# A change to a kernel

A Trainium2 kernel in raw Bass. Each change is traced through the code before it is run; then its result is given, and at the end why.

## The inputs

The reference program's inputs, by name, type and shape:

~~~text
L0_attn_x: float32 [16, 256, 128]
L0_attn_W_kv: float32 [128, 32]
L0_attn_g_kv: float32 [32]
L0_attn_W_kdec: float32 [32, 128]
L0_attn_W_vdec: float32 [32, 128]
L0_attn_W_q: float32 [128, 64]
L0_attn_W_qdec: float32 [64, 128]
L0_attn_W_krope: float32 [128, 512]
L0_attn_W_qrope: float32 [64, 512]
L0_attn_W_o: float32 [128, 128]
L0_ffn_router_w: float32 [128, 8]
L0_ffn_router_b: float32 [8]
L0_ffn_routed_w1: float32 [8, 128, 64]
L0_ffn_routed_w3: float32 [8, 128, 64]
L0_ffn_routed_w2: float32 [8, 64, 128]
L0_ffn_shared_w1: float32 [2, 128, 64]
L0_ffn_shared_w3: float32 [2, 128, 64]
L0_ffn_shared_w2: float32 [2, 64, 128]
L1_attn_Wq: float32 [128, 128]
L1_attn_Wk: float32 [128, 128]
L1_attn_Wv: float32 [128, 128]
L1_attn_Wo: float32 [128, 128]
L1_attn_rel_emb: float32 [32, 16]
L1_ffn_gate_w: float32 [8, 128]
L1_ffn_gate_b: float32 [8]
L1_ffn_w1: float32 [8, 512, 128]
L1_ffn_b1: float32 [8, 512]
L1_ffn_w2: float32 [8, 128, 512]
L1_ffn_b2: float32 [8, 128]
L2_attn_Wq: float32 [128, 256]
L2_attn_Wk: float32 [128, 256]
L2_attn_Wv: float32 [128, 256]
L2_attn_Wo: float32 [256, 128]
L2_ffn_gamma_light: float32 [128]
L2_ffn_wq_light: float32 [128, 512]
L2_ffn_wkv_light: float32 [128, 1024]
L2_ffn_wo_light: float32 [512, 128]
L2_ffn_q_routing_token: float32 [128]
L2_ffn_kv_routing_token: float32 [128]
L2_ffn_gamma_heavy: float32 [128]
L2_ffn_wq_heavy: float32 [128, 512]
L2_ffn_wkv_heavy: float32 [1024, 128]
L2_ffn_wo_heavy: float32 [512, 128]
L3_attn_Wqkv_w: float32 [3072, 128]
L3_attn_Wqkv_b: float32 [3072]
L3_attn_Wo_w: float32 [128, 1024]
L3_attn_Wo_b: float32 [128]
L3_attn_ghost: float32 [16]
L3_ffn_index_b: int32 [256]
L3_ffn_index_t: int32 [256]
L3_ffn_sw1: float32 [64, 128]
L3_ffn_sb1: float32 [64]
L3_ffn_sw2: float32 [64, 128]
L3_ffn_sb2: float32 [64]
L3_ffn_sw3: float32 [128, 64]
L3_ffn_sb3: float32 [128]
L3_ffn_s_ln_g: float32 [64]
L3_ffn_s_ln_b: float32 [64]
L3_ffn_sg_w: float32 [1, 128]
L3_ffn_sg_b: float32 [1]
L3_ffn_eg_w: float32 [8, 128]
L3_ffn_eg_b: float32 [8]
L3_ffn_exp_bias: float32 [8]
L3_ffn_ew1: float32 [8, 64, 128]
L3_ffn_eb1: float32 [8, 64]
L3_ffn_ew2: float32 [8, 64, 128]
L3_ffn_eb2: float32 [8, 64]
L3_ffn_ew3: float32 [8, 128, 64]
L3_ffn_eb3: float32 [8, 128]
L3_ffn_sel_ln_g: float32 [64]
L3_ffn_sel_ln_b: float32 [64]
~~~

## The kernel

This version passes the check below. Parts that the changes do not touch are left out, as marked.

~~~python
import math
from contextlib import ExitStack
import numpy as np
import concourse.bass as bass
from concourse import mybir
ALU = mybir.AluOpType
ACT = mybir.ActivationFunctionType
AX = mybir.AxisListType
F32 = mybir.dt.float32
U32 = mybir.dt.uint32
P = 128
BATCH, SEQ, DM = 16, 256, 128
TILES = BATCH * SEQ // P
# ... lines 14 to 16 left out
CREDIT = 1
BANK = 512
W_COLS = (5760, 8944)
def rope_tables(dim, heads_rows, content, scale, through=1.0):
# ... lines 21 to 25 left out
    one = np.concatenate([np.full((content, SEQ), through, np.float32), c], 0)
    two = np.concatenate([np.zeros((content, SEQ), np.float32), s], 0)
# ... lines 28 to 71 left out
    at, out, resident, staged = 0, {}, [], {}
# ... lines 73 to 81 left out
class Core:
    def __init__(self, nc, ctx, dram):
        self.nc, self.dram = nc, dram
        self.at, table, _ = shape_constants()
        self.X = ctx.enter_context(nc.sbuf_tensor("X", [P, TILES, DM], F32))
        self.XT = ctx.enter_context(nc.sbuf_tensor("XT", [P, (BATCH + 2) * SEQ], F32))
        self.cst = ctx.enter_context(nc.sbuf_tensor("cst", [P, table.shape[1]], F32))
        self.mv = ctx.enter_context(nc.sbuf_tensor("mv", [P, TILES, 2], F32))
        self.rstd = ctx.enter_context(nc.sbuf_tensor("rstd", [P, TILES], F32))
        self.W = [ctx.enter_context(nc.sbuf_tensor(f"W{i}", [P, W_COLS[i]], F32)) for i in range(2)]
        self.bank = [ctx.enter_context(nc.psum_tensor(f"bank{i}", [P, BANK], F32)) for i in range(8)]
        self.weights_in = [ctx.enter_context(nc.semaphore(f"weights_in{k}")) for k in range(8)]
        self.carried = ctx.enter_context(nc.semaphore("carried"))
        self.consts_in = ctx.enter_context(nc.semaphore("consts_in"))
    def const(self, name, rows=P):
        if name in STAGED:
            return weight(self, STAGED[name], name)[0:rows, :]
        a, n = self.at[name]
        return self.cst[0:rows, a:a + n]
def place_weights(items, region_cols):
    at, out = 0, {}
    for name, rows, cols in items:
        out[name] = (rows, at, cols)
        at += cols
# ... lines 106 to 112 stand in the diff
        ("l1_wv", 128, 128), ("l1_rel", 32, 16), ("l1_wo", 128, 256), ("rope8q", 128, 512), ("rope8k", 128, 512), ("bucket", 128, 383),
        ("future", 128, 383)],
# ... lines 115 to 130 left out
LAYOUT = {k: place_weights(v, W_COLS[k % 2]) for k, v in WEIGHTS.items()}
def weight(core, k, name):
    rows, at, cols = LAYOUT[k][name]
    return core.W[k % 2][0:rows, at:at + cols]
def load_weights(core, eng, k):
    for name, rows, cols in WEIGHTS[k]:
# ... lines 137 to 141 left out
        eng.dma_start(weight(core, k, name), src).then_inc(core.weights_in[k], 16)
# ... lines 143 to 162 left out
def normalize_stage(core, ctx, n, into=None, beside=None, next_weights=(), follow=None):
    nc, X, XT = core.nc, core.X, core.XT
    G = 4
    GROUPS = TILES // G
# ... lines 167 to 248 left out
class Epilogue:
    def __init__(self, wo):
        self.wo = wo
    def alloc(self, sb, B):
        pass
    def dve(self, dve, core, B, S, i, e, xt, y):
        dve.tensor_tensor(xt, y, xt, ALU.add).then_inc(S["residual"], 1)
def bias_setup_stage(core, ctx, bias):
# ... lines 257 to 262 left out
    with ExitStack() as mem:
        mem.callback(retire, core, credited)
        rows = mem.enter_context(nc.sbuf_tensor("bias_rows_sb", [16, 383], F32))
# ... lines 266 to 283 left out
        def _(sp):
            give_credit(sp, credited)
            sp.wait_ge(rows_out, 1 + CREDIT)
            sp.dma_start(scratch, rows[:, :]).then_inc(rows_stored, 16)
# ... lines 288 to 291 left out
        def _(act):
            for g in range(8):
                act.wait_ge(flip_mm, g + 1 + CREDIT)
                act.activation(bias[:, 2 * g:2 * g + 2, :].rearrange("p h c -> p (h c)"), core.bank[g % 2][:, :],
                               ACT.Copy).then_inc(flip_out, 1)
def opening_stage(core, ctx, F, rkv, next_weights=()):
    nc, X, XT, bank = core.nc, core.X, core.XT, core.bank
    G = 4
    GROUPS = TILES // G
# ... lines 301 to 303 left out
    with ExitStack() as mem:
        mem.callback(retire, core, credited)
        sb = lambda s, shape: mem.enter_context(nc.sbuf_tensor(f"open_{s}", shape, F32))
# ... lines 307 to 309 left out
        fold_in, gained, folded, folded_out = sem("fold_in"), sem("gained"), sem("folded"), sem("folded_out")
        turned, copied, latents, squared, summed = sem("turned"), sem("copied"), sem("latents"), sem("squared"), sem("summed")
# ... lines 312 to 319 stand in the diff
        ident = core.const("ident")
        block = mem.enter_context(nc.Block())
        @block.sync
        def _(sp):
            give_credit(sp, credited)
            sp.dma_start(core.cst[:, :], core.dram["consts"]).then_inc(core.consts_in, 16)
            for name in EARLY[0]:
                sp.dma_start(weight(core, 0, name), core.dram[name]).then_inc(fold_in, 16)
            x = core.dram["x"].rearrange("(t p) d -> p t d", p=P)
            for k in range(LOADS):
                part = slice(k * TILES // LOADS, (k + 1) * TILES // LOADS)
                sp.dma_start(X[:, part, :], x[:, part, :]).then_inc(x_loaded[k], 16)
            for k in next_weights:
                load_weights(core, sp, k)
# ... lines 334 to 342 stand in the diff
            pe.wait_ge(core.consts_in, 16)
            def multiply(h):
# ... lines 345 to 349 left out
            def sums(h):
                pe.wait_ge(squared, h + 1 + CREDIT)
                for k in range(4):
                    mm = pe.matmul(bank[2][:, 16 * h + 4 * k:16 * h + 4 * k + 4], squares[:, h, k * P:(k + 1) * P], means,
                                   start=True, stop=True)
# ... lines 355 to 362 stand in the diff
                if g == GROUPS // 2:
                    multiply(0)
                if g == GROUPS - 2:
# ... lines 366 to 369 left out
        def _(act):
            nc.scalar.preload_act_table_set("sqrt_and_others")
            for g in range(GROUPS):
                act.wait_ge(turned, g + 1 + CREDIT)
                act.activation(XT[:, g * BANK:(g + 1) * BANK], bank[g][:, :], ACT.Copy).then_inc(copied, 1)
                if g in (GROUPS // 2 + 1, GROUPS - 1):
                    h = g // (GROUPS - 1)
# ... lines 377 to 379 left out
            act.activation(std[:, :], rkv[:, 0:TILES], ACT.Sqrt).then_inc(std_ready, 1)
        @block.vector
        def _(dve):
            dve.wait_ge(credited[-1], CREDIT)
            dve.memset(XT[:, TOK:], 0.0)
            dve.memset(rkv[:, TILES:], 0.0)
            dve.wait_ge(fold_in, 16 * len(EARLY[0]) + CREDIT)
# ... lines 387 to 397 stand in the diff
            dve.tensor_scalar(rkv[:, 0:TILES].rearrange("p (h c k) -> p h c k", h=2, c=4),
                              bank[2][:, 0:TILES].rearrange("p (h k c) -> p h c k", h=2, k=4), 1e-6, None, ALU.add
                              ).then_inc(mean_ready, 1)
            dve.wait_ge(std_ready, 1 + CREDIT)
            dve.reciprocal(rkv[:, 0:TILES], std[:, :])
class Narrow:
    H = 16
    def __init__(self, dv, per, early, late, place, column, late_first=False):
        self.dv, self.per, self.place, self.column = dv, per, place, column
        self.blocks = self.H // (4 * per)
        self.cols = self.blocks * P
        early, late = [(0, heads, P) for heads in early], [(1, heads, SEQ) for heads in late]
        self.units = late + early if late_first else early + late
        self.late_first = late_first
        self.quads = len(self.units) // 4
        self.second = len(late if late_first else early) // 4
        self.at = {}
        for qt in range(2):
            order = [h for t, heads, kw in self.units if t == qt for h in heads]
            for n, h in enumerate(order):
                self.at[qt, h] = n
        self.slot = {}
        for h in range(self.H):
            block, group, k = column(h)
            self.slot[h] = (block * 4 + group) * per + k
# ... lines 423 to 427 left out
    def runs(self, u):
        qt, heads, kw = self.units[u]
        out = []
        for n, h in enumerate(heads):
            r0, rows, c, x = self.place(h)
# ... lines 433 to 440 left out
L0_HEADS = Narrow(
# ... lines 442 to 461 left out
    return sorted(range(hd.H), key=lambda h: hd.slot[h])
# ... lines 463 to 472 left out
def narrow_stage(core, ctx, n, hd, steps, epilogue, next_weights=(), head_bias=False, weights_of=None):
    nc, X, XT = core.nc, core.X, core.XT
    wk = n if weights_of is None else weights_of
    H, units, blocks, cols, per = hd.H, hd.units, hd.blocks, hd.cols, hd.per
    NQ = hd.quads
# ... lines 478 to 484 left out
    sb = lambda s, shape, dt=F32: mem.enter_context(nc.sbuf_tensor(f"a{n}_{s}", shape, dt))
    with mem:
        mem.callback(retire, core, credited)
        sbank, tbank, O, PRE = core.bank[0:4], core.bank[4:6], core.bank[6], core.bank[7]
        lanes = steps.lanes
        y_bank, d_bank = (0, 1) if lanes == 1 else (3, 1)
        YB, DB = sbank[y_bank], sbank[d_bank]
        LANE = [PRE, sbank[0]]
        FIRST = [PRE, O, tbank[0], tbank[1]]
        B = {}
        B["xs"] = [sb(f"xs{i}", [P, SEQ]) for i in range(2)]
# ... lines 496 to 503 left out
        on = sb("on", [P, cols])
        B["bias"] = sb("bias", [P, H, SEQ]) if head_bias else None
        S = {}
# ... lines 507 to 519 left out
        NS = steps.count
# ... lines 521 to 570 left out
        def _(pe):
            pe.wait_ge(core.weights_in[wk], loaded_count(wk))
            def scores(i, s):
                b, q = divmod(s, NQ)
                steps.wait_q_and_k(pe, S, 2 * i + b, q)
                if q == 0:
                    if isinstance(i, int) and i == 0 and s == 0:
                        pe.wait_ge(S["step_out0"], NS // lanes + CREDIT)
                pe.wait_ge(S["masked"], total(i, 2 * U, 4 * s) + CREDIT)
                if lanes == 2:
                    pe.wait_ge(S["step_out1"], total(i, NS, b * NS // 2 + NS // 2 + q * NS // NQ // 2) + CREDIT)
# ... lines 582 to 584 left out
                if steps.content:
                    for j in range(4):
                        qt, heads, kw = units[4 * q + j]
                        r0, rows, c, x = hd.place(heads[0])
# ... lines 589 to 591 left out
                for j, col, heads in [r for four in zip(*work, strict=True) for r in four]:
                    qt, all_heads, kw = units[4 * q + j]
                    r0, rows, c, x = hd.place(heads[0])
# ... lines 595 to 610 left out
            def values(i, s):
# ... lines 612 to 615 left out
                if q == 0:
                    per_lane = NS // lanes
                    pe.wait_ge(S[steps.out_of(NS - 1)], total(i, 2 * per_lane, (s // NQ + 1) * per_lane) + CREDIT)
# ... lines 619 to 631 left out
            def masks_done(i, s, j):
                pe.wait_ge(S["masked"], total(i, 2 * U, 4 * s + j + 1 if in_loop(i) else 0) + CREDIT)
# ... lines 634 to 648 left out
            def repeat_turn(i, s, e):
                masks_done(i, s, r_bank(e))
                pe.wait_ge(S["repeated"], 4 * i + e + 1 + CREDIT)
                pe.wait_ge(S["normed"], 4 * i + e + CREDIT)
                for k in range(blocks):
                    mm = pe.transpose(sbank[r_bank(e)][:, k * P:(k + 1) * P], rx[:, k * P:(k + 1) * P], ident)
# ... lines 655 to 669 stand in the diff
                for j in steps_at(s, place):
                    step(i, s // NQ + 1, j)
# ... lines 672 to 703 left out
        def _(dve):
# ... lines 705 to 731 left out
            def norm(i, e):
                dve.wait_ge(S["rep_turned"], 4 * i + e + 1 + CREDIT)
                dve.wait_ge(S["projected"], 4 * i + e + CREDIT)
                dve.tensor_tensor(on[:, :], osb[e % 2][:, :], sbank[r_bank(e)][:, 0:cols], ALU.mult).then_inc(S["normed"], 1)
# ... lines 736 to 755 left out
            def step(i, b, j, first=False):
                seq = 2 * i + b
                if steps.engine[j] == "dve":
                    dve.wait_ge(S["step_mm"], seq * NS + j + 1 + CREDIT)
# ... lines 760 to 879 left out
        def _(pool):
            def copy_x(i, b):
                seq = 2 * i + b
                pool.wait_ge(S["step_mm"], total(i, 2 * NS, (b - 1) * NS) + CREDIT)
                carry_waits(core, pool)
                steps.copy_x(pool, core, B, S, b % 2, seq)
                pool.tensor_copy(B["xs"][b % 2][:, :], XT[:, bass.ds(seq * SEQ, SEQ)]).then_inc(S["x_copied"], 1)
# ... lines 887 to 896 left out
            def repeat(i, e):
# ... lines 898 to 901 left out
                dst = bass.AP(whole.tensor, whole.offset, [list(whole.ap[0]), [32, 4 * blocks], [hd.dv, per], [1, hd.dv]])
                src = rden[:, :].rearrange("p (g k) -> p g k", k=per).unsqueeze(3).to_broadcast([P, 4 * blocks, per, hd.dv])
                pool.tensor_copy(dst, src).then_inc(S["repeated"], 1)
# ... lines 905 to 927 left out
class NarrowSteps:
    roped = False
    ropes = 0
    content = False
    lanes = 1
# ... lines 933 to 943 left out
    def count(self):
        return len(self.kinds)
    def out_of(self, j):
# ... lines 947 to 952 stand in the diff
        return pool.tensor_tensor(dst, src.to_broadcast([rows, n, SEQ]), mask.unsqueeze(2).to_broadcast([rows, n, SEQ]),
                                  ALU.mult)
class RotaryNarrow(NarrowSteps):
    roped = True
    ropes = 2
    def __init__(self, stage, hd):
        self.kinds = ["q", "k", "v"]
        self.engine = ["dve"] * 3
        self.stage, self.hd = stage, hd
# ... lines 962 to 964 left out
        B["kx"] = [sb(f"kx{i}", [P, 4, SEQ]) for i in range(2)]
        B["tt"] = [sb(f"tt{i}", [P, 2, SEQ]) for i in range(2)]
    def wait_q_and_k(self, pe, S, seq, q):
# ... lines 968 to 970 left out
        pe.wait_ge(S["rope_added"], 2 * (seq + 1) + CREDIT)
    def pe(self, pe, core, B, S, PRE, j, b, seq):
        w = lambda s: weight(core, self.stage, s)
        if self.kinds[j] in "qk":
            k = self.kinds[j]
            pe.matmul(PRE[:, 0:SEQ], w(f"l1_w{k}"), B["xs"][b][:, :], start=True, stop=True)
            return pe.matmul(PRE[:, SEQ:2 * SEQ], w(f"l1_w{k}rot"), B["xs"][b][:, :], start=True, stop=True)
        for t in range(2):
            mm = pe.matmul(PRE[:, t * P:(t + 1) * P], B["xs"][b][:, t * P:(t + 1) * P], w("l1_wv"), start=True, stop=True)
        return mm
    def dve(self, dve, core, B, S, PRE, j, b, seq):
        if self.kinds[j] in "qk":
            table = core.const("rope8" + self.kinds[j])
            return dve.tensor_tensor(B["tt"][j % 2][:, :, :].rearrange("p a b -> p (a b)"), PRE[:, :], table, ALU.mult)
        return dve.tensor_copy(own_columns(self.hd, B["v"][b], 0, 2),
                               PRE[:, 0:2 * P].rearrange("p (g k d) -> p g k d", k=self.hd.per, d=self.hd.dv))
    def pool(self, pool, core, B, S, j, b, seq):
        kind = self.kinds[j]
        if kind == "v":
            return
        pool.wait_ge(S[self.out_of(j)], self.nth_out(seq, j) + CREDIT)
        dst = B["q"][b] if kind == "q" else B["k"]
        tt = B["tt"][j % 2]
        if kind == "k":
            pool.wait_ge(S["k_ready"], seq + CREDIT)
        pool.tensor_tensor(dst[:, 0, :], tt[:, 0, :], tt[:, 1, :], ALU.add).then_inc(S["rope_added"], 1)
        if kind == "k":
            pool.wait_ge(S["rope_added"], 2 * seq + 2 + CREDIT)
            self.spread(pool, core, B["kx"][b][:, :, :], B["k"][:, 0:1, :], core.const("heads8"), P, 4
                        ).then_inc(S["k_ready"], 1)
class PlainNarrow(NarrowSteps):
    def __init__(self, stage, hd):
        self.kinds = ["q", "k", "v"]
        self.engine = ["act", "act", "dve"]
        self.stage, self.hd = stage, hd
# ... lines 1006 to 1008 left out
        B["kx"] = [sb(f"kx{i}", [P, 4, SEQ]) for i in range(2)]
    def wait_q_and_k(self, pe, S, seq, q):
# ... lines 1011 to 1013 left out
        pe.wait_ge(S[self.out_of(1)], self.nth_out(seq, 1) + CREDIT)
# ... lines 1015 to 1017 left out
    def pe(self, pe, core, B, S, PRE, j, b, seq):
        kind = self.kinds[j]
        w = weight(core, self.stage, "l2_w" + kind)
        for c in range(2):
            part = PRE[:, c * SEQ:(c + 1) * SEQ]
            if kind == "v":
                mm = pe.matmul(part, B["xs"][b][:, c * P:(c + 1) * P], w, start=True, stop=True)
            else:
                mm = pe.matmul(part, w[:, c * P:(c + 1) * P], B["xs"][b][:, :], start=True, stop=True)
        return mm
    def act(self, act, core, B, S, PRE, j, b, seq):
        q = self.kinds[j] == "q"
        dst = B["q"][b] if q else B["k"]
        return act.activation(dst[:, :, :].rearrange("p c t -> p (c t)"), PRE[:, :], ACT.Copy,
                              scale=-1.0 / math.sqrt(8.0) if q else 1.0)
    def dve(self, dve, core, B, S, PRE, j, b, seq):
        return dve.tensor_copy(own_columns(self.hd, B["v"][b], 0, 2), PRE[:, :].rearrange("p (g k d) -> p g k d", k=1, d=16))
    def pool(self, pool, core, B, S, j, b, seq):
        if self.kinds[j] != "k":
            return
        pool.wait_ge(S[self.out_of(j)], self.nth_out(seq, j) + CREDIT)
        for c in range(2):
            ins = self.spread(pool, core, B["kx"][b][:, 2 * c:2 * c + 2, :], B["k"][:, c:c + 1, :], core.const("heads16"), P, 2)
        ins.then_inc(S["k_ready"], 1)
class LatentNarrow(NarrowSteps):
    roped = True
# ... lines 1044 to 1053 stand in the diff
        B["qc"] = [sb(f"qc{i}", [P, SEQ]) for i in range(2)]
        B["kc"] = [sb(f"kc{i}", [P, 4, SEQ]) for i in range(2)]
# ... lines 1056 to 1062 stand in the diff
    def copy_x(self, pool, core, B, S, b, seq):
        two = [P, 2, P]
        pool.tensor_tensor(B["rms_diagonal"][b][:, :, :], over(core.const("ident"), two, 1),
                           over(self.rkv[:, bass.ds(seq * 2, 2)], two, 2), ALU.mult).then_inc(S["diagonal"], 1)
# ... lines 1067 to 1121 stand in the diff
def l2_attention(core, ctx, next_weights=()):
    narrow_stage(core, ctx, 4, L2_HEADS, PlainNarrow(4, L2_HEADS), Epilogue(weight(core, 4, "l2_wo")),
                 next_weights=next_weights)
def l0_attention(core, ctx, first_weights=(), next_weights=()):
# ... lines 1126 to 1134 stand in the diff
def group_moments(dve, core, B, G, sems):
    stats, aggregated, kept = sems
# ... lines 1137 to 1153 left out
class TokenProducts:
    BANKS = ((0, 2), (1, 3))
    def __init__(self, core, w):
        self.core, self.w = core, w
    def alloc(self, sb, sem):
        self.rows = sb("rows", [P, 2, BANK])
        self.rows_mm, self.rows_out, self.products = sem("rows_mm"), sem("rows_out"), sem("products")
    def multiply(self, pe, h):
        bank = self.core.bank[self.BANKS[h][0]]
# ... lines 1163 to 1166 left out
    def copy_out(self, act, h):
        act.wait_ge(self.rows_mm, h + 1 + CREDIT)
        act.activation(self.rows[:, h, :], self.core.bank[self.BANKS[h][0]][:, :], ACT.Copy).then_inc(self.rows_out, 1)
# ... lines 1170 to 1177 left out
class Gates:
    def __init__(self, core, stage, w, b):
        self.core, self.stage, self.w, self.b = core, stage, weight(core, stage, w), weight(core, stage, b)
        self.products = TokenProducts(core, self.w)
    def alloc(self, sb, sem):
        self.lg, self.eq, self.one, self.two, self.rest = [sb(s, SHE) for s in ("lg", "eq", "one", "two", "rest")]
# ... lines 1184 to 1202 left out
class L0Gates(Gates):
    def __init__(self, core, rows, rows_stored):
        super().__init__(core, 1, "l0_rw", "l0_rb")
        self.rows, self.rows_stored = rows, rows_stored
# ... lines 1207 to 1216 left out
    def pe(self, pe):
        pe.wait_ge(self.ready, 1 + CREDIT)
        for h in range(2):
            mm = pe.transpose(self.core.bank[1][:, h * P:(h + 1) * P], flat(self.gates)[:, h * P:(h + 1) * P],
                              self.core.const("ident"))
        mm.then_inc(self.turned, 1)
# ... lines 1223 to 1245 left out
class L1Gates(Gates):
    def __init__(self, core, moved, R, x_sorted, blanked, scattered):
        super().__init__(core, 3, "l1_gw", "l1_gb")
        self.moved, self.R, self.x_sorted, self.blanked, self.scattered = moved, R, x_sorted, blanked, scattered
    def alloc(self, sb, sem):
        super().alloc(sb, sem)
        self.ex, self.sc, self.win, self.gate, self.sums, self.pos, self.full = [
            sb(s, SHE) for s in ("ex", "sc", "win", "gate", "sums", "pos", "full")]
        self.tiles, self.start, self.shift = [sb(s, [P, 8]) for s in ("tiles", "start", "shift")]
# ... lines 1255 to 1257 left out
    def const(self, name):
        return weight(self.core, 3, name)
    def sync(self, sp):
        pass
    def pe(self, pe):
        pe.wait_ge(self.ready, 1 + CREDIT)
        pe.matmul(self.core.bank[1][:, 0:TILES * 8], self.const("l1_upto"), flat(self.win), start=True, stop=True)
        pe.matmul(self.core.bank[2][:, 0:TILES * 8], self.const("l1_ones"), flat(self.win), start=True, stop=True
                  ).then_inc(self.counted, 1)
# ... lines 1267 to 1282 left out
        lg, sc, one, two, win, pos = self.lg, self.sc, self.one, self.two, self.win, self.pos
# ... lines 1284 to 1324 left out
def l0_ffn(core, ctx, first_weights=(), next_weights=()):
# ... lines 1326 to 1328 left out
    with ExitStack() as mem:
# ... lines 1330 to 1332 left out
        normalize_stage(core, ctx, 1, next_weights=first_weights, follow=L0Gates(core, gate_rows, rows_stored))
        mem.callback(retire, core, credited)
        sb = lambda s, shape, dt=F32: mem.enter_context(nc.sbuf_tensor(f"f0_{s}", shape, dt))
# ... lines 1336 to 1340 left out
        B = {"stat": sb("stat", [P, 4, 6]), "mv": sb("mv", [P, 4, 2])}
# ... lines 1342 to 1346 left out
        bank = core.bank
# ... lines 1348 to 1399 left out
        def _(dve):
            with dve.Fori(0, 4) as i:
                for g in range(2):
                    for p in range(PAIRS):
# ... lines 1404 to 1406 left out
                        dst = prod[u % 2][:, :] if p < 4 else hid[g][:, p, :]
# ... lines 1408 to 1423 left out
def l1_ffn(core, ctx, next_weights=(), later_weights=()):
    nc, X, XT = core.nc, core.X, core.XT
    NT = SORTED
    GROUPS = NT // 4
    ROWS = NT * P
    x_sorted = nc.dram_tensor("x_sorted", (ROWS, ROW), F32, kind="Internal").ap()
    y_rows = nc.dram_tensor("y_rows", (TOK + ROWS, DM), F32, kind="Internal").ap()
    with ExitStack() as outer:
# ... lines 1432 to 1436 left out
        R = {"expert": osb("expert", [P, NT], mybir.dt.int32), "place": osb("place", [P, TILES], U32)}
# ... lines 1438 to 1442 left out
        normalize_stage(core, ctx, 3, next_weights=next_weights, into=moved, beside=blank,
                        follow=L1Gates(core, moved, R, x_sorted, blanked, scattered))
        credited = []
        sem = lambda s: new_sem(core, ctx, f"f1_{s}", credited)
        with ExitStack() as mem:
# ... lines 1448 to 1480 left out
            def _(sp):
# ... lines 1482 to 1484 left out
                def load(G):
                    rows = x_sorted[G * BANK:(G + 1) * BANK, :].rearrange("(t p) d -> p t d", p=P)
# ... lines 1487 to 1503 left out
                for g in range(TILES // 4):
                    rows = y_rows[g * BANK:(g + 1) * BANK, :].rearrange("(t p) d -> p t d", p=P)
# ... lines 1506 to 1621 left out
SELT = NSEL // P
def l3_ffn(core, ctx):
# ... lines 1624 to 1627 left out
    ROWS = HF + 1 + 8
    w = lambda s: weight(core, 7, s)
    ident, bank = core.const("ident"), core.bank
# ... lines 1631 to 1634 left out
        sb = lambda s, shape, dt=F32: mem.enter_context(nc.sbuf_tensor(f"f3_{s}", shape, dt))
# ... lines 1636 to 1641 left out
        folded = sb("folded", [ROWS, P])
# ... lines 1643 to 1647 left out
        NS = TILES + 2 * SELT
# ... lines 1649 to 1678 left out
        tiles = lambda g: slice(G4 * g, G4 * g + G4)
# ... lines 1680 to 1861 left out
                ins = dve.tensor_copy(num[:, k, SELT:C], w(name + "row").bitcast(mybir.dt.int32))
# ... lines 1863 to 1973 left out
NQ = 128
DESCENTS = 50
class Wide:
    def __init__(self, H, quads, parts, ends, ring, causal=False, queries=SEQ):
        self.H, self.quads, self.parts, self.ends, self.ring = H, quads, parts, ends, ring
        self.causal, self.queries = causal, queries
        self.chunks = H // 2
        self.places = 1 + max(place for quad in parts for _, _, place in quad)
# ... lines 1982 to 1997 left out
def wide_stage(core, ctx, n, hd, steps, epilogue, moments=True, next_weights=(), ghost=None, weights_of=None, beside=None):
    nc, X, XT = core.nc, core.X, core.XT
    wk = n if weights_of is None else weights_of
    NQ, NE = len(hd.quads), len(hd.ends)
    NB = hd.ring
    ROUNDS = BATCH // NB
    R, E = NB * NQ, NB * NE
    NS = steps.count
    halves = [(q, units, e, place) for q, quad in enumerate(hd.parts) for units, e, place in quad]
    NH = len(halves)
    before = [sum(len(quad) for quad in hd.parts[:q]) for q in range(NQ + 1)]
# ... lines 2009 to 2014 left out
    sb = lambda s, shape, dt=F32: mem.enter_context(nc.sbuf_tensor(f"a{n}_{s}", shape, dt))
# ... lines 2016 to 2018 left out
        FIRST = [sbank[2], sbank[3], obank[0], obank[1]]
        B = {}
        B["xs"] = [sb(f"xs{i}", [P, SEQ]) for i in range(2)]
# ... lines 2022 to 2028 left out
        on = [sb(f"on{i}", [P, hd.places * BANK]) for i in range(2)]
        zero = None if hd.causal else sb("zero", [P, SEQ])
        S = {}
# ... lines 2032 to 2036 left out
        tiles = 2 // NE
# ... lines 2038 to 2143 left out
            def masks_done(i, s, j):
                pe.wait_ge(S["masked"], total(i, 4 * R, 4 * s + j + 1 if in_loop(i) else 0) + CREDIT)
# ... lines 2146 to 2409 left out
                pool.tensor_copy(B["xs"][b % 2][:, :], XT[:, bass.ds(seq * SEQ, SEQ)]).then_inc(S["x_copied"], 1)
# ... lines 2411 to 2447 left out
    def __init__(self, stage, names, H, scale, biases=None, value_scale=None):
        self.stage, self.names, self.H, self.scale, self.biases, self.value_scale = stage, names, H, scale, biases, value_scale
        n = H // 4
        self.kinds = ["q"] * n + ["k"] * n + ["v"] * n
        self.engine = ["act"] * (2 * n) + ["dve"] * n
# ... lines 2453 to 2467 left out
    def out_of(self, j):
        return f"step_out{j % 2}"
    def nth_out(self, seq, j):
        return seq * (self.count // 2) + j // 2 + 1
    def nth(self, j):
        return j - self.kinds.index(self.kinds[j])
    def pe(self, pe, core, B, S, bank, j, b, seq):
        kind, r, xs = self.kinds[j], self.nth(j), B["xs"][b % 2]
        w = weight(core, self.stage, self.names["qkv".index(kind)])
        if kind == "v":
            t, part = divmod(r, self.H // 8)
            return pe.matmul(bank[:, :], xs[:, t * P:(t + 1) * P], w[:, part * BANK:(part + 1) * BANK], start=True, stop=True)
        for c in range(2):
            a = (2 * r + c) * P
            mm = pe.matmul(bank[:, c * SEQ:(c + 1) * SEQ], w[:, a:a + P], xs[:, :], start=True, stop=True)
        return mm
    def act(self, act, core, B, S, bank, j, b, seq):
        r, q = self.nth(j), self.kinds[j] == "q"
        dst = B["q" if q else "k"][b % 2]
# ... lines 2487 to 2498 left out
        dst = v[:, t, part * BANK:(part + 1) * BANK]
# ... lines 2500 to 2505 left out
class SelectedSteps(WideSteps):
    def __init__(self, stage, names, H, scale, value_scale, normed, rank):
        super().__init__(stage, names, H, scale, value_scale=value_scale)
        self.kinds = ["g", "q"] + ["k"] * 2 + ["v"] * 2
        self.engine = ["act"] * 4 + ["dve"] * 2
        self.normed, self.rank = normed, rank
# ... lines 2512 to 2524 left out
    def pe(self, pe, core, B, S, bank, j, b, seq):
        kind = self.kinds[j]
        if kind == "g":
            pe.wait_ge(S["onehot"], seq + 1 + CREDIT)
            for t in range(2):
                pe.transpose(bank[:, t * P:(t + 1) * P], B["onehot"][b % 2][:, t, :], core.const("ident"))
            for t in range(2):
                mm = pe.matmul(bank[:, 2 * P:3 * P], B["xtok"][b % 2][:, t, :],
                               B["onehot"][b % 2][:, t, :], start=(t == 0), stop=(t == 1))
            return mm
        if kind == "q":
            pe.wait_ge(S[self.out_of(0)], self.nth_out(seq, 0) + CREDIT)
            w = weight(core, self.stage, self.names[0])
            for c in range(4):
                mm = pe.matmul(bank[:, c * P:(c + 1) * P], w[:, c * P:(c + 1) * P], B["picked"][b % 4][:, 2 * P:3 * P],
                               start=True, stop=True)
            return mm
        return super().pe(pe, core, B, S, bank, j, b, seq)
# ... lines 2543 to 2549 left out
class WideEpilogue:
    scatters = False
    copies = ("act", "dve", "act", "dve")
    def __init__(self, wo, bo=None):
        self.wo, self.bo = wo, bo
# ... lines 2555 to 2571 left out
class UnitEpilogue(WideEpilogue):
    def __init__(self, wo, unit, factors):
        super().__init__(wo)
        self.unit, self.factors = unit, factors
# ... lines 2576 to 2578 left out
class ScatterEpilogue(WideEpilogue):
    scatters = True
    def __init__(self, wo, factors):
        super().__init__(wo)
        self.factors = factors
# ... lines 2584 to 2609 left out
def l3_attention(core, ctx, next_weights=()):
    steps = WideSteps(6, ("l3_wq", "l3_wk", "l3_wv"), 16, -1.0 / 8.0, biases=("l3_bq", "l3_bk", "l3_bv"))
    wide_stage(core, ctx, 6, L3_WIDE, steps, WideEpilogue(weight(core, 6, "l3_wo"), weight(core, 6, "l3_bo")),
               next_weights=next_weights, ghost="l3_ghost")
class Descent:
    PLACES = 4
    def __init__(self, core, mem):
        sb = lambda s, cols: mem.enter_context(core.nc.sbuf_tensor(f"d_{s}", [2 * BATCH, cols], F32))
        self.s, self.t, self.junk = sb("s", SEQ), sb("t", SEQ), sb("junk", SEQ)
        self.smax, self.na, self.nm, self.S, self.L = [sb(n, 1) for n in ("smax", "na", "nm", "S", "L")]
        self.logk = core.const("logk", 2 * BATCH)
        assert 4 * self.PLACES * (BATCH // 4 - 1) + 1 == DESCENTS - 1
# ... lines 2622 to 2647 left out
def routing_start(core, ctx, D, unit, length, next_weights=()):
    nc, X, XT, bank = core.nc, core.X, core.XT, core.bank
    G = 4
    GROUPS = TILES // G
    R = 2 * BATCH
# ... lines 2653 to 2657 left out
        sb = lambda s, shape: mem.enter_context(nc.sbuf_tensor(f"rs_{s}", shape, F32))
# ... lines 2659 to 2759 left out
def routing_finish(core, ctx, D, VS, SQ, rank, unit):
    nc, bank = core.nc, core.bank
    R = 2 * BATCH
# ... lines 2763 to 2766 left out
    with ExitStack() as mem:
        mem.callback(retire, core, credited)
        sb = lambda s, shape, dt=F32: mem.enter_context(nc.sbuf_tensor(f"r_{s}", shape, dt))
        sc, u, sel, ones, picked, place, row = [sb(n, [R, SEQ]) for n in (
            "sc", "u", "sel", "ones", "picked", "place", "row")]
# ... lines 2772 to 2805 left out
        def _(act):
# ... lines 2807 to 2813 left out
            act.activation(VS[:, 0:BATCH, :], by_row[:, BATCH:R, :], ACT.Copy).then_inc(turned_out, 1)
        @block.vector
        def _(dve):
# ... lines 2817 to 2838 left out
            dve.tensor_scalar(chosen[:, :], rank[:, 0:TILES], float(NQ), None, ALU.is_lt).then_inc(chosen_out, 1)
# ... lines 2840 to 2842 left out
def l2_ffn(core, ctx, first_weights=(), next_weights=()):
    with ExitStack() as mem:
        sb = lambda s, shape: mem.enter_context(core.nc.sbuf_tensor(s, shape, F32))
        VS, SQ = sb("VS", [P, BATCH + 1, 2]), sb("SQ", [P, TILES])
        unit, rank, length = sb("unit", [P, TILES + 4, DM]), sb("rank", [P, TILES + 4]), sb("length", [P, TILES])
# ... lines 2848 to 2878 left out
def half_swapped(a, H, d):
    return a.reshape(a.shape[0], H, 2, d // 2)[:, :, ::-1].reshape(a.shape)
# ... lines 2881 to 2883 left out
    return np.pad(w, ((0, 0), (0, 32 - w.shape[1])))
def lay_out(v):
# ... lines 2886 to 2896 stand in the diff
    for k in "13":
        w = np.concatenate([v[f"L0_ffn_routed_w{k}"], v[f"L0_ffn_shared_w{k}"]], 0)
        o[f"l0_w{k}"] = w.transpose(1, 0, 2).reshape(P, 640)
    o["l0_w2"] = chunked(np.concatenate([v["L0_ffn_routed_w2"], v["L0_ffn_shared_w2"]], 0).reshape(640, P))
    for k in "qk":
        o[f"l1_w{k}"] = v[f"L1_attn_W{k}"]
        o[f"l1_w{k}rot"] = half_swapped(v[f"L1_attn_W{k}"], 16, 8)
    o["l1_wv"], o["l1_rel"] = in_value_order(L1_HEADS, v["L1_attn_Wv"]), v["L1_attn_rel_emb"]
    o["l1_wo"] = in_output_rows(L1_HEADS, v["L1_attn_Wo"])
    o["l1_gw"], o["l1_gb"] = column_group(v["L1_ffn_gate_w"].T), v["L1_ffn_gate_b"].reshape(1, 8)
# ... lines 2907 to 2947 left out
    fold = np.eye(73, dtype=np.float32)
# ... lines 2949 to 2964 left out
def kernel(**inputs):
# ... lines 2966 to 2974 left out
    for name, a in arrays.items():
        a = np.ascontiguousarray(a)
        given["in_" + name] = a
        dram[name] = nc.dram_tensor("in_" + name, a.shape, mybir.dt.from_np(a.dtype), kind="ExternalInput").ap()
    dram["out"] = nc.dram_tensor("out_x", (TOK, DM), F32, kind="ExternalOutput").ap()
# ... lines 2980 to 2982 left out
~~~

## The check

Each version is built for the chip and then run in the instruction-level simulator with its race detector on. The run must end, and the outputs must be finite and agree with the reference within bounds. A version can fail by a data race, a semaphore race, a deadlock, NaN or inf, wrong values, a read of memory that it has not written, or a refusal by the build. The simulator fills memory that was never written with NaN and refuses most reads of bytes that still belong to an earlier tile.

## Change 1, to the kernel above

~~~diff
--- before.py
+++ after.py
@@ -106,7 +106,7 @@
     assert at <= region_cols, (at, region_cols)
     return out
 WEIGHTS = {
-    0: [("l0_kv", 128, 36), ("l0_fold", 64, 1665), ("l0_wkrope", 128, 512), ("l0_wkrot", 128, 512),
+    0: [("l0_kv", 128, 36), ("l0_fold", 64, 641), ("l0_wqq", 128, 128), ("l0_wqr", 128, 512), ("l0_wkrope", 128, 512), ("l0_wkrot", 128, 512),
         ("l0_wo", 128, 256), ("rope32q", 128, 512), ("rope32k", 128, 512), ("ones", 128, 128)],
     1: [("l0_rw", 128, 32), ("l0_rb", 128, 8), ("l0_w1", 128, 640), ("l0_w3", 128, 640), ("l0_w2", 128, 640)],
     2: [("l1_wq", 128, 128), ("l1_wqrot", 128, 128), ("l1_wk", 128, 128), ("l1_wkrot", 128, 128),
@@ -312,8 +312,8 @@
         mean_ready, std_ready = sem("mean_ready"), sem("std_ready")
         sem("credits")
         all_fold, at, fold = weight(core, 0, "l0_fold"), 0, {}
-        for name, rows, cols in (("wqT", 64, 128), ("wqall", 64, 640), ("wqrot", 64, 512), ("wkvT", 32, 128), ("wkdec", 32, 128),
-                                 ("wvdec", 32, 128), ("gkv", 32, 1)):
+        for name, rows, cols in (("wqT", 64, 128), ("wqdec", 64, 128), ("wkvT", 32, 128), ("wkdec", 32, 128), ("wvdec", 32, 128),
+                                 ("gkv", 32, 1)):
             fold[name] = all_fold[0:rows, at:at + cols]
             at += cols
         wkv, means = weight(core, 0, "l0_kv")[:, 0:32], weight(core, 0, "l0_kv")[:, 32:36]
@@ -334,9 +334,7 @@
         @block.tensor
         def _(pe):
             pe.wait_ge(fold_in, 16 * len(EARLY[0]) + CREDIT)
-            pe.matmul(bank[5][:, :], fold["wqT"], fold["wqall"][:, P:], start=True, stop=True).then_inc(folded, 1)
-            pe.matmul(bank[6][:, :], fold["wqT"], fold["wqrot"], start=True, stop=True).then_inc(folded, 1)
-            pe.matmul(bank[7][:, 0:P], fold["wqT"], fold["wqall"][:, 0:P], start=True, stop=True)
+            pe.matmul(bank[7][:, 0:P], fold["wqT"], fold["wqdec"], start=True, stop=True)
             pe.wait_ge(gained, 2 + CREDIT)
             pe.matmul(bank[7][:, P:2 * P], fold["wkvT"], kdec[:, :], start=True, stop=True)
             pe.matmul(bank[7][:, 2 * P:3 * P], fold["wkvT"], vdec[:, :], start=True, stop=True).then_inc(folded, 1)
@@ -355,8 +353,8 @@
                 mm.then_inc(summed, 1)
             for g in range(GROUPS):
                 pe.wait_ge(x_loaded[g * LOADS // GROUPS], 16 + CREDIT)
-                if g >= 5:
-                    pe.wait_ge(folded_out, g - 4 + CREDIT)
+                if g == GROUPS - 1:
+                    pe.wait_ge(folded_out, 1 + CREDIT)
                 for t in range(G):
                     mm = pe.transpose(bank[g][:, t * P:(t + 1) * P], X[:, g * G + t, :], ident)
                 mm.then_inc(turned, 1)
@@ -387,11 +385,7 @@
             dve.tensor_scalar(kdec[:, :], fold["wkdec"], fold["gkv"], None, ALU.mult).then_inc(gained, 1)
             dve.tensor_scalar(vdec[:, :], fold["wvdec"], fold["gkv"], None, ALU.mult).then_inc(gained, 1)
             dve.wait_ge(folded, 1 + CREDIT)
-            dve.tensor_copy(F["q"][:, P:], bank[5][:, :]).then_inc(folded_out, 1)
-            dve.wait_ge(folded, 2 + CREDIT)
-            dve.tensor_copy(F["qrot"][:, :], bank[6][:, :]).then_inc(folded_out, 1)
-            dve.wait_ge(folded, 3 + CREDIT)
-            dve.tensor_copy(F["q"][:, 0:P], bank[7][:, 0:P])
+            dve.tensor_copy(F["qc"][:, :], bank[7][:, 0:P])
             dve.tensor_copy(F["kc"][:, :], bank[7][:, P:2 * P])
             dve.tensor_copy(F["v"][:, :], bank[7][:, 2 * P:3 * P]).then_inc(folded_out, 1)
             dve.wait_ge(summed, 2 + CREDIT)
@@ -655,15 +649,21 @@
                 mm.then_inc(S["rep_turned"], 1)
             def step(i, b, j, first=False):
                 seq = 2 * i + b
-                if not first:
-                    pe.wait_ge(S[steps.out_of(j)], steps.nth_out(seq, j) - 1 + CREDIT)
-                    if j % lanes:
-                        masks_done(i, b * NQ - NQ + j * NQ // NS, 0)
-                elif j >= len(FIRST):
-                    pe.wait_ge(S[steps.out_of(j)], steps.nth_out(0, j - len(FIRST)) + CREDIT)
+                together = steps.together(j)
+                for k in together:
+                    if not first:
+                        pe.wait_ge(S[steps.out_of(k)], steps.nth_out(seq, k) - 1 + CREDIT)
+                        if k % lanes:
+                            masks_done(i, b * NQ - NQ + k * NQ // NS, 0)
+                    elif k >= len(FIRST):
+                        pe.wait_ge(S[steps.out_of(k)], steps.nth_out(0, k - len(FIRST)) + CREDIT)
                 if j == 0:
                     pe.wait_ge(S["x_copied"], seq + 1 + CREDIT)
-                steps.pe(pe, core, B, S, FIRST[j % len(FIRST)] if first else LANE[j % lanes], j, b % 2, seq).then_inc(S["step_mm"], 1)
+                banks = [FIRST[k % len(FIRST)] if first else LANE[k % lanes] for k in together]
+                if len(together) == 2:
+                    steps.pair(pe, B, S, banks, j, b % 2, seq).then_inc(S["step_mm"], 2)
+                elif together:
+                    steps.pe(pe, core, B, S, banks[0], j, b % 2, seq).then_inc(S["step_mm"], 1)
             for j in range(NS):
                 step(0, 0, j, True)
             def steps_in(i, s, place):
@@ -947,6 +947,8 @@
         return f"step_out{j % self.lanes}"
     def nth_out(self, seq, j):
         return seq * (self.count // self.lanes) + j // self.lanes + 1
+    def together(self, j):
+        return [j]
     def rank(self, j):
         return sum(1 for k in self.kinds[:j] if k in "qk")
     def spread(self, pool, core, dst, src, mask, rows, n):
@@ -1044,10 +1046,10 @@
     ropes = 8
     content = True
     lanes = 2
-    def __init__(self, hd, rkv, F):
-        self.kinds = ["rms", "cq", "ck"] + ["q", "q", "k", "k"] * 2 + ["v"]
-        self.engine = ["act", "act", "dve"] + ["dve"] * 9
-        self.hd, self.rkv, self.F = hd, rkv, F
+    def __init__(self, hd, rkv, F, wqr):
+        self.kinds = ["rms", "cq", "q", "q", "ck", "k", "q", "q", "k", "k", "k", "v"]
+        self.engine = ["act", "act"] + ["dve"] * 10
+        self.hd, self.rkv, self.F, self.wqr = hd, rkv, F, wqr
     def alloc(self, sb, sem, B, S):
         B["q"] = [sb(f"q{i}", [P, 4, SEQ]) for i in range(2)]
         B["kx"] = [sb(f"k{i}", [P, 4, SEQ]) for i in range(2)]
@@ -1056,7 +1058,7 @@
         B["ck"] = sb("ck", [P, 1, SEQ])
         B["tt"] = [sb(f"tt{i}", [P, 2, SEQ]) for i in range(2)]
         B["rms_diagonal"] = [sb(f"rms_diagonal{i}", [P, 2, P]) for i in range(2)]
-        B["rms"] = [sb(f"rms{i}", [P, SEQ]) for i in range(2)]
+        B["rms_latent"] = [sb(f"rms_latent{i}", [P, 2, SEQ]) for i in range(2)]
         S["diagonal"] = sem("diagonal")
     def chunk(self, j):
         return self.kinds[:j].count(self.kinds[j])
@@ -1067,55 +1069,75 @@
     def wait_q_and_k(self, pe, S, seq, q):
         if q == 0:
             pe.wait_ge(S["k_ready"], seq + 1 + CREDIT)
-            pe.wait_ge(S["rope_added"], 8 * seq + 4 + CREDIT)
+            pe.wait_ge(S["rope_added"], 8 * seq + 6 + CREDIT)
             pe.wait_ge(S[self.out_of(1)], self.nth_out(seq, 1) + CREDIT)
         if q == 1:
             pe.wait_ge(S["rope_added"], 8 * seq + 8 + CREDIT)
+    def together(self, j):
+        if self.kinds[j] != "q":
+            return [j]
+        return [j, j + 1] if self.chunk(j) % 2 == 0 else []
     def pe(self, pe, core, B, S, PRE, j, b, seq):
         kind, F, xs = self.kinds[j], self.F, B["xs"][b]
         if kind == "rms":
+            pe.matmul(PRE[:, SEQ:2 * SEQ], weight(core, 0, "l0_wqq"), xs[:, :], start=True, stop=True)
             pe.wait_ge(S["diagonal"], seq + 1 + CREDIT)
             return pe.matmul(PRE[:, 0:SEQ], core.const("ones"), B["rms_diagonal"][b][:, :, :], start=True, stop=True)
         if kind in ("cq", "ck"):
-            w = F["q"][:, 0:P] if kind == "cq" else F["kc"][:, :]
-            return pe.matmul(PRE[:, 0:SEQ], w, xs[:, :], start=True, stop=True)
+            return pe.matmul(PRE[:, 0:SEQ], F["qc" if kind == "cq" else "kc"][:, :], xs[:, :], start=True, stop=True)
         if kind == "v":
             for t in range(2):
                 mm = pe.matmul(PRE[:, t * P:(t + 1) * P], xs[:, t * P:(t + 1) * P], F["v"][:, :], start=True, stop=True)
             return mm
         c = self.chunk(j) * P
-        w = F["q"][:, P + c:P + c + P] if kind == "q" else weight(core, 0, "l0_wkrope")[:, c:c + P]
-        rot = F["qrot"][:, c:c + P] if kind == "q" else weight(core, 0, "l0_wkrot")[:, c:c + P]
-        pe.matmul(PRE[:, 0:SEQ], w, xs[:, :], start=True, stop=True)
-        return pe.matmul(PRE[:, SEQ:2 * SEQ], rot, xs[:, :], start=True, stop=True)
+        pe.matmul(PRE[:, 0:SEQ], weight(core, 0, "l0_wkrope")[:, c:c + P], xs[:, :], start=True, stop=True)
+        return pe.matmul(PRE[:, SEQ:2 * SEQ], weight(core, 0, "l0_wkrot")[:, c:c + P], xs[:, :], start=True, stop=True)
+    def pair(self, pe, B, S, banks, j, b, seq):
+        pe.wait_ge(S[self.out_of(0)], self.nth_out(seq, 0) + CREDIT)
+        for k in range(2):
+            c = self.chunk(j + k) * P
+            for upper in range(2):
+                rows = slice(64 * upper, 64 * upper + 64)
+                mm = pe.matmul(banks[upper][:, k * SEQ:(k + 1) * SEQ], self.wqr[rows, c:c + P],
+                               B["rms_latent"][b][rows, 1, :], start=True, stop=True)
+        return mm
     def act(self, act, core, B, S, PRE, j, b, seq):
         if self.kinds[j] == "rms":
-            return act.activation(B["rms"][b][:, :], PRE[:, 0:SEQ], ACT.Copy)
+            return act.activation(B["rms_latent"][b][:, :, :].rearrange("p a t -> p (a t)"), PRE[:, :], ACT.Copy)
         return act.activation(B["qc"][b][:, :], PRE[:, 0:SEQ], ACT.Copy, scale=-1.0 / math.sqrt(40.0))
     def dve(self, dve, core, B, S, PRE, j, b, seq):
         kind = self.kinds[j]
         if kind == "ck":
             dve.wait_ge(S[self.out_of(0)], self.nth_out(seq, 0) + CREDIT)
             dve.wait_ge(S["k_ready"], seq + CREDIT)
-            return dve.tensor_tensor(B["ck"][:, 0, :], PRE[:, 0:SEQ], B["rms"][b][:, :], ALU.mult)
+            return dve.tensor_tensor(B["ck"][:, 0, :], PRE[:, 0:SEQ], B["rms_latent"][b][:, 0, :], ALU.mult)
         if kind == "v":
             for t in range(2):
                 ins = dve.tensor_scalar(own_columns(self.hd, B["v"][b], t, 1),
                                         PRE[:, t * P:(t + 1) * P].rearrange("p (g k d) -> p g k d", k=2, d=8),
                                         self.rkv[:, bass.ds(seq * 2 + t, 1)], None, ALU.mult)
             return ins
-        return dve.tensor_tensor(B["tt"][self.rank(j) % 2][:, :, :].rearrange("p a b -> p (a b)"), PRE[:, :],
-                                 core.const("rope32" + kind), ALU.mult)
+        tt = B["tt"][self.rank(j) % 2]
+        if kind == "k":
+            return dve.tensor_tensor(tt[:, :, :].rearrange("p a b -> p (a b)"), PRE[:, :], core.const("rope32k"), ALU.mult)
+        half = self.chunk(j) % 2
+        return dve.tensor_tensor(tt[:, :, :], PRE[:, :].rearrange("p (a b) -> p a b", a=2),
+                                 over(core.const("rope32q")[:, half * SEQ:(half + 1) * SEQ], [P, 2, SEQ], 1), ALU.mult)
     def pool(self, pool, core, B, S, j, b, seq):
         kind = self.kinds[j]
         if kind == "ck":
             pool.wait_ge(S[self.out_of(j)], self.nth_out(seq, j) + CREDIT)
             self.spread(pool, core, B["kc"][b][:, :, :], B["ck"][:, 0:1, :], core.const("heads8"), P, 4).then_inc(S["k_ready"], 1)
-        if kind in "qk":
+        if kind == "k":
             pool.wait_ge(S[self.out_of(j)], self.nth_out(seq, j) + CREDIT)
             tt = B["tt"][self.rank(j) % 2]
-            dst = B["q"][b] if kind == "q" else B["kx"][b]
-            pool.tensor_tensor(dst[:, self.chunk(j), :], tt[:, 0, :], tt[:, 1, :], ALU.add).then_inc(S["rope_added"], 1)
+            pool.tensor_tensor(B["kx"][b][:, self.chunk(j), :], tt[:, 0, :], tt[:, 1, :], ALU.add).then_inc(S["rope_added"], 1)
+        if kind == "q" and self.chunk(j) % 2:
+            c = self.chunk(j)
+            pool.wait_ge(S[self.out_of(j - 1)], self.nth_out(seq, j - 1) + CREDIT)
+            pool.wait_ge(S[self.out_of(j)], self.nth_out(seq, j) + CREDIT)
+            pool.tensor_tensor(B["q"][b][:, c - 1:c + 1, :], B["tt"][0][:, :, :], B["tt"][1][:, :, :], ALU.add
+                               ).then_inc(S["rope_added"], 2)
 def l1_attention(core, ctx, next_weights=()):
     narrow_stage(core, ctx, 2, L1_HEADS, RotaryNarrow(2, L1_HEADS), Epilogue(weight(core, 2, "l1_wo")),
                  next_weights=next_weights, head_bias=True)
@@ -1126,9 +1148,9 @@
     with ExitStack() as mem:
         rkv = mem.enter_context(core.nc.sbuf_tensor("rkv", [P, TILES + 4], F32))
         F = {s: mem.enter_context(core.nc.sbuf_tensor(f"folded_{s}", [P, n], F32))
-             for s, n in (("q", 640), ("qrot", 512), ("kc", P), ("v", P))}
+             for s, n in (("qc", P), ("kc", P), ("v", P))}
         opening_stage(core, ctx, F, rkv, next_weights=first_weights)
-        narrow_stage(core, ctx, 0, L0_HEADS, LatentNarrow(L0_HEADS, rkv, F), Epilogue(weight(core, 0, "l0_wo")),
+        narrow_stage(core, ctx, 0, L0_HEADS, LatentNarrow(L0_HEADS, rkv, F, weight(core, 0, "l0_wqr")), Epilogue(weight(core, 0, "l0_wo")),
                      next_weights=next_weights)
 def over(ap, shape, axis):
     return ap.unsqueeze(axis).to_broadcast(shape)
@@ -2886,11 +2908,13 @@
     o = {}
     content = lambda w: w.reshape(-1, 4, 4, 8).transpose(0, 2, 1, 3).reshape(-1, P)
     qr, kr = v["L0_attn_W_qrope"], v["L0_attn_W_krope"]
-    fold = [v["L0_attn_W_q"].T, content(v["L0_attn_W_qdec"]), qr, half_swapped(qr, 16, 32), v["L0_attn_W_kv"].T,
+    fold = [v["L0_attn_W_q"].T, content(v["L0_attn_W_qdec"]), v["L0_attn_W_kv"].T,
             content(v["L0_attn_W_kdec"]), in_value_order(L0_HEADS, v["L0_attn_W_vdec"]), v["L0_attn_g_kv"].reshape(32, 1)]
     o["l0_fold"] = np.concatenate([np.pad(a, ((0, 64 - a.shape[0]), (0, 0))) for a in fold], 1)
     means = np.repeat(np.eye(4, dtype=np.float32), 32, 0) / np.float32(32)
     o["l0_kv"] = np.concatenate([v["L0_attn_W_kv"], means], 1)
+    o["l0_wqq"] = np.concatenate([v["L0_attn_W_q"], v["L0_attn_W_q"]], 1)
+    o["l0_wqr"] = np.concatenate([qr, half_swapped(qr, 16, 32)], 0)
     o["l0_wkrope"], o["l0_wkrot"] = kr, half_swapped(kr, 16, 32)
     o["l0_wo"] = in_output_rows(L0_HEADS, v["L0_attn_W_o"])
     o["l0_rw"], o["l0_rb"] = column_group(v["L0_ffn_router_w"]), v["L0_ffn_router_b"].reshape(1, 8)
~~~

### Trace

1. The diff, hunk by hunk.
 - `WEIGHTS[0]`: `l0_fold` shrinks from 1665 to 641 columns. `l0_wqq` (128x128) and `l0_wqr` (128x512) are added.
 - Opening fold table: `wqall` and `wqrot` go, `wqdec` enters.
 - Opening PE: the folds into banks 5 and 6 go, bank 7 stays. `folded` now counts 1.
 - Opening PE transposes: the `folded_out` wait stays only at g = 7.
 - Opening DVE: three copies out of bank 7 and one `folded_out`.
 - `narrow_stage.step`: groups steps by `together(j)`. A pair adds 2 to `step_mm`.
 - `NarrowSteps.together`: default `[j]`.
 - `LatentNarrow`: new `kinds`, `rms_latent` buffer, `pair`, DVE table halves, Pool pair add, `rope_added` threshold 6.
 - `l0_attention`: tiles `folded_qc`, `kc`, `v`. Host: new `l0_fold`, `l0_wqq`, `l0_wqr`.

2. Fold columns. 128 + 128 + 128 + 128 + 128 + 1 = 641, and the host concatenates W_q.T, qdec, W_kv.T, kdec, vdec, g in that order. Region 0 totals 36+641+128+512+512+512+256+512+512+128 = 3749 columns, under 5760. The folded tiles drop by 1024 columns (4096 B) and `rms_latent` adds 512 columns (2048 B), so space closes.

3. Opening semaphores. PE writes bank 7 columns 0:128, waits `gained` for 2, writes the other two parts, then increments `folded` once. DVE raises `gained` twice before waiting for `folded` 1, so there is no cycle. DVE then raises `folded_out` to 1. Are banks 5 and 6 still guarded at g = 5, 6? Nothing writes them before those transposes in the printed lines. Bank 7 is guarded by `if g == GROUPS - 1: pe.wait_ge(folded_out, 1 + CREDIT)`. Any other waits on these names would be in lines left out.

4. Are the new weights written before use? The host makes `o["l0_wqq"]` = [W_q, W_q], 128x128, and `l0_wqr` = qr above its swapped form, 128x512. `load_weights` walks `WEIGHTS[k]`; its filter is left out. The narrow stage begins with `pe.wait_ge(core.weights_in[wk], loaded_count(wk))`.

5. Algebra. Before, the rope query was (W_q qr)^T x. Now `rms_latent[:, 1, :]` holds W_q^T x in rows 0-63 and again in rows 64-127. Rows 0-63 times qr give the plain part in `banks[0]`; rows 64-127 times the swapped form give the rotated part in `banks[1]`. Column half k holds chunk c+k. DVE at the even chunk multiplies both halves by table columns 0:256, and at the odd chunk by 256:512. The Pool sum gives both chunks. `over(..., [P, 2, SEQ], 1)` matches `PRE` viewed as [P, 2, 256].

6. `tt` slots. Kinds are rms, cq, q, q, ck, k, q, q, k, k, k, v. Since "ck" is not a substring of "qk", ranks are j2:0, j3:1, j5:2, j6:3, j7:4, j8:5, j9:6, j10:7. The second pair puts the cosine part in tt[1] and the sine part in tt[0]; does that break Pool? The addition is symmetric, so no. `rope_added` per sequence runs 2 (j3), 3 (j5), 5 (j7), 6, 7, 8. The DVE wait protecting `tt` is left out. A reuse rule of rank r waiting for 8*seq + r - 1 would hold: rank 3 needs 2, rank 4 needs 3, rank 5 needs 4 and gets 5, and the next rank 0 needs 7. Rank 1 needs 8*seq, so the pair itself does not block.

7. Does `rope_added` 8*seq + 6 cover quad 0? Six means pair, k0, pair, k1: all q chunks plus k chunks 0 and 1, a superset of the old four. Could scores wait for step 8 before PE has issued it? The same `scores` waits for `step_out1` at b*6 + 6 when q = 0, which is all lane-1 steps of its own sequence, j = 11 included. Steps through 11 must thus already be issued, so the higher threshold adds no cycle.

8. Pair in the first pass. FIRST is banks 7, 6, 4, 5. Pair (2,3) uses banks 4 and 5. j4 reuses bank 7 after `step_out0` 1, and j5 reuses bank 6 after `step_out1` 1. Pair (6,7) waits for `step_out0` 2 and `step_out1` 2, then takes banks 4 and 5 again. In `pair`, the wait on out 0 follows step 0's issue, and ACT needs only `step_mm` 1.

9. Is `step_out1` ambiguous in the first pass? ACT raises it for j1 and DVE for j3, and the printed lines show no order between them. The old list also had ACT at j1 and DVE at j3, with the j5 wait for 1. Any ordering would be in the left-out lines of the engine steps, so this remains an unresolved risk. On `step_out0` the new pair wait puts rms before j2.

10. Steady pass. Banks are 7 and 0. The pair waits for both lanes: for (2,3), out of j0 and of j1; for (6,7), out of j4 and j5. Bank 0 also needs `masks_done` at quad k*NQ//NS. NQ is derived from left-out units; 4 early lists of four heads and 8 late lists of two would give 12 units and NQ = 3. Then k = 3 maps to quad 0, as does j = 2; k = 7 and j = 6 map to quad 1. The odd steps 1 and 5 already demanded those masks, so moving 3 and 7 one step earlier asks for no later quad. The scores wait of 2 lane-1 outs per quad (1,3 / 5,7 / 9,11) is unchanged. The placement of ACT and DVE steps is left out.

11. `step_mm` by 2. Only PE raises it; DVE j2 and j3 wait for seq*12 + 3 and + 4, both met at once. The Trainium skill's TensorE page says matmuls complete in program order even across row groups, so one increment on the last covers all four. The PSUM page's hazard is two row tiles in one bank at the same time; here row tile 0 writes only `banks[0]` and row tile 64 only `banks[1]`. Operands start at partitions 0 and 64 on both sides, which is legal.

12. `rms_latent` lifetime. ACT writes slot b for seq after `step_mm` seq*12 + 1, which follows the pairs of seq-2. DVE's ck read of seq-2 is j4, lane 0, and PE's step 0 waits for `step_out0` seq*6, which includes it. Pair reads follow the explicit wait on out 0. DVE's ck waits for out 0 too. The rms step now fills all 512 columns of `PRE` before ACT copies them; each matmul is its own `start=True` group, so clearing the bank's bits costs no data. `xs` is waited for at j == 0, before the new matmul.

13. Pool q writes of two chunks: the readers of slot b are the scores of seq-2, issued on PE before this pair, whose `step_mm` feeds DVE and then Pool. The pair add waits on both `out_of(j - 1)` and `out_of(j)`, so both `tt` halves exist. `ck` is still guarded by `k_ready`.

14. Weighing. No printed line yields a fault. The riskiest new access is the pair writing bank 0 one step early; it is closed by the loop over `together` with `masks_done` and the `step_out` waits. What remains is step placement and the first-pass `step_out1` order, in lines left out. The forecast is a pass.

Verdict before the run: it passes the check (chance of passing: 75 in 100).

### Result

The version passed the check. It also gave the right result on a Trainium2 chip.

## Why change 1 passed

A near version failed with a data race:

~~~text
PsumBankConflict: PSUM bank conflict (core 0): PE WRITE(bank4) and the earlier PE WRITE(bank4) both use PSUM bank 4, partitions 0-31, and nothing orders them: the earlier instruction is PE instruction #55 and engine PE is only synchronized with PE instructions through #53. PSUM collision: two Tensor Engine matmuls from different row tiles (stationary operands at SBUF partitions 0 and 64, tiling mode 64x128) write the same PSUM bank quadrant (partitions 0-127 and 0-127) without ordering. The PE array runs different row tiles of one tiling mode concurrently; on trn2 this is NRT error 1004 (PSUM_COLLISION) at 4 or more fp32 columns per matmul and silently wrong sums at 1-2 columns.
[cut]
~~~

From that version to this one:

~~~diff
--- before.py
+++ after.py
@@ -1095,8 +1095,10 @@
     def pair(self, pe, B, S, banks, j, b, seq):
         pe.wait_ge(S[self.out_of(0)], self.nth_out(seq, 0) + CREDIT)
-        for upper, k in ((0, 0), (1, 1), (1, 0), (0, 1)):
-            c, rows = self.chunk(j + k) * P, slice(64 * upper, 64 * upper + 64)
-            mm = pe.matmul(banks[k][:, upper * SEQ:(upper + 1) * SEQ], self.wqr[rows, c:c + P], B["rms_latent"][b][rows, 1, :],
-                           start=True, stop=True)
+        for k in range(2):
+            c = self.chunk(j + k) * P
+            for upper in range(2):
+                rows = slice(64 * upper, 64 * upper + 64)
+                mm = pe.matmul(banks[upper][:, k * SEQ:(k + 1) * SEQ], self.wqr[rows, c:c + P],
+                               B["rms_latent"][b][rows, 1, :], start=True, stop=True)
         return mm
     def act(self, act, core, B, S, PRE, j, b, seq):
@@ -1116,6 +1118,10 @@
                                         self.rkv[:, bass.ds(seq * 2 + t, 1)], None, ALU.mult)
             return ins
-        return dve.tensor_tensor(B["tt"][self.rank(j) % 2][:, :, :].rearrange("p a b -> p (a b)"), PRE[:, :],
-                                 core.const("rope32" + kind), ALU.mult)
+        tt = B["tt"][self.rank(j) % 2]
+        if kind == "k":
+            return dve.tensor_tensor(tt[:, :, :].rearrange("p a b -> p (a b)"), PRE[:, :], core.const("rope32k"), ALU.mult)
+        half = self.chunk(j) % 2
+        return dve.tensor_tensor(tt[:, :, :], PRE[:, :].rearrange("p (a b) -> p a b", a=2),
+                                 over(core.const("rope32q")[:, half * SEQ:(half + 1) * SEQ], [P, 2, SEQ], 1), ALU.mult)
     def pool(self, pool, core, B, S, j, b, seq):
         kind = self.kinds[j]
@@ -1123,9 +1129,14 @@
             pool.wait_ge(S[self.out_of(j)], self.nth_out(seq, j) + CREDIT)
             self.spread(pool, core, B["kc"][b][:, :, :], B["ck"][:, 0:1, :], core.const("heads8"), P, 4).then_inc(S["k_ready"], 1)
-        if kind in "qk":
+        if kind == "k":
             pool.wait_ge(S[self.out_of(j)], self.nth_out(seq, j) + CREDIT)
             tt = B["tt"][self.rank(j) % 2]
-            dst = B["q"][b] if kind == "q" else B["kx"][b]
-            pool.tensor_tensor(dst[:, self.chunk(j), :], tt[:, 0, :], tt[:, 1, :], ALU.add).then_inc(S["rope_added"], 1)
+            pool.tensor_tensor(B["kx"][b][:, self.chunk(j), :], tt[:, 0, :], tt[:, 1, :], ALU.add).then_inc(S["rope_added"], 1)
+        if kind == "q" and self.chunk(j) % 2:
+            c = self.chunk(j)
+            pool.wait_ge(S[self.out_of(j - 1)], self.nth_out(seq, j - 1) + CREDIT)
+            pool.wait_ge(S[self.out_of(j)], self.nth_out(seq, j) + CREDIT)
+            pool.tensor_tensor(B["q"][b][:, c - 1:c + 1, :], B["tt"][0][:, :, :], B["tt"][1][:, :, :], ALU.add
+                               ).then_inc(S["rope_added"], 2)
 def l1_attention(core, ctx, next_weights=()):
     narrow_stage(core, ctx, 2, L1_HEADS, RotaryNarrow(2, L1_HEADS), Epilogue(weight(core, 2, "l1_wo")),
~~~

The change could most easily have broken in `pair`, where four 64-row matmuls run from two row tiles, stationary operands at partitions 0 and 64. The PSUM skill page says different row tiles must not access one bank at the same time, and the message states the same rule for the checker: two such writes to one bank quadrant need ordering.

The line that keeps it right is `banks[upper][:, k * SEQ:(k + 1) * SEQ]`. With `rows = slice(64 * upper, 64 * upper + 64)`, row tile 0 writes only `banks[0]` and row tile 64 only `banks[1]`, for both k.

The near version wrote `banks[k][:, upper * SEQ:(upper + 1) * SEQ]` in the order (0,0), (1,1), (1,0), (0,1). Each bank then received both row tiles, in different columns, with no wait between. In the first pass, steps 2 and 3 take `tbank[0]` and `tbank[1]`, that is banks 4 and 5; the message names bank 4 and partitions 0 and 64. Its two writes are likely (0,0) and (1,0), since these are the two of the four that write `banks[0]`, which is bank 4 there.

Splitting by row tile puts the plain products of two chunks in one bank and the rotated ones in the other. The DVE table halves and the Pool add of `B["tt"][0]` and `B["tt"][1]` match that layout.

The trace in hindsight. Step 11 decided it: it cites the row-tile rule and shows each row tile keeps to its own bank. The run settles the doubt of step 9 about `step_out1` in the first pass for the checker, as no race was reported. Steps 3, 4, 6, 9, 10 and 13 rested in part on left-out lines: other waits, the load filter, the `tt` guard, step placement, and the order of scores against the pair; step 10 also assumed its unit list. In the part above, the matching of #55 to one matmul is only likely: the message gives no number for the later write.

To carry over. When matmuls with half-height operands at different start partitions are issued back to back, list each one's row tile and output bank, and check that no bank receives two row tiles without a wait, even at disjoint columns.
